# Pool-side ordering of the constant-row copies before the attention loop, and the waits ahead of the LayerNorm apply for the next pair

A Trainium2 kernel in raw Bass, reviewed for correctness before it was run.

## The reference

~~~python
import numpy as np
import jax
import jax.numpy as jnp
def _softmax(x, axis=-1):
    return jax.nn.softmax(x, axis=axis)
def _gelu(x):
    return jax.nn.gelu(x, approximate=True)
def _silu(x):
    return jax.nn.silu(x)
def _sigmoid(x):
    return jax.nn.sigmoid(x)
def _layernorm(x, axis=-1, eps=1e-05):
    m = jnp.mean(x, axis=axis, keepdims=True)
    v = jnp.var(x, axis=axis, keepdims=True)
    return (x - m) / jnp.sqrt(v + eps)
def _scatter_add(tgt, idx, src, axis=0):
    return tgt.at[idx].add(src)
def _segment_sum(src, seg, n):
    return jax.ops.segment_sum(src, seg, n)
kernel_name = 'mk_early_fusion_d1_tok_img4096_r4_9c5c8c'
def setup_inputs(seed: int=0):
    np.random.seed(seed)
    _w = jnp.asarray
    def _rec_inputs():
        import jax
        import jax.numpy as jnp
        _rk = jax.random.key(seed)
        x = -0.00348982 + 0.707501 * jax.random.normal(jax.random.fold_in(_rk, 1), (16, 128, 64, 2), jnp.float32)
        txt = 6.73332e-06 + 0.02 * jax.random.normal(jax.random.fold_in(_rk, 2), (16, 77, 1024), jnp.float32)
        return (x, txt)
    x, txt = _rec_inputs()
    def _L0_tok_setup():
        import jax, jax.numpy as jnp
        import numpy as np
        H, N, S, CH, LEN = (128, 64, 128, 1, 1024)
        def _s4d_kernel(log_dt, C, B, inv_A_real, A_imag, L):
            dt = jnp.exp(log_dt)
            Cc = C[..., 0] + 1j * C[..., 1]
            Bc = B[..., 0] + 1j * B[..., 1]
            A = -jnp.exp(inv_A_real) + 1j * A_imag
            rep = H // A.shape[0]
            A = jnp.tile(A, (rep, 1))
            Bc = jnp.tile(Bc, (rep, 1))
            dtA = A * dt[:, None]
            Cc = Bc[None, :, :] * Cc
            Cc = Cc * (jnp.exp(dtA) - 1.0) / A
            ell = jnp.arange(L, dtype=jnp.float32)
            V = jnp.exp(dtA[:, :, None] * ell)
            K = 2.0 * jnp.einsum('chn,hnl->chl', Cc, V).real
            return K.astype(jnp.float32)
        key = jax.random.key(seed)
        k1, k2 = jax.random.split(key, 2)
        log_dt = jax.random.uniform(k1, (H,), minval=float(np.log(0.001)), maxval=float(np.log(0.1))).astype(jnp.float32)
        inv_A_real = jnp.full((S, N), float(np.log(0.5)), dtype=jnp.float32)
        A_imag = jnp.tile((np.pi * jnp.arange(N, dtype=jnp.float32))[None, :], (S, 1))
        B = jnp.stack([jnp.ones((S, N), jnp.float32), jnp.zeros((S, N), jnp.float32)], axis=-1)
        C = (jax.random.normal(k2, (CH, H, N, 2)) * 0.5 ** 0.5).astype(jnp.float32)
        return {'log_dt': log_dt, 'C': C, 'B': B, 'inv_A_real': inv_A_real, 'A_imag': A_imag, 'L': LEN}
    _L0_tok_all = _L0_tok_setup()
    _L0_tok_in = {k: v for k, v in _L0_tok_all.items() if k in ('log_dt', 'B', 'inv_A_real', 'A_imag')}
    del _L0_tok_all
    def _L0_attn_setup():
        import math
        import jax, jax.numpy as jnp
        import numpy as np
        NUM_HEADS = 32
        HIDDEN = 1024
        HEAD_DIM = HIDDEN // NUM_HEADS
        NEG_INF = -1e+30
        def _alibi_slopes(n: int) -> jnp.ndarray:
            cp2 = 2 ** math.floor(math.log2(n))
            base = 2.0 ** (-2.0 ** (-(math.log2(cp2) - 3)))
            slopes = base ** np.arange(1, cp2 + 1, dtype=np.float64)
            if cp2 != n:
                extra_base = 2.0 ** (-2.0 ** (-(math.log2(2 * cp2) - 3)))
                rem = min(cp2, n - cp2)
                extra = extra_base ** np.arange(1, 1 + 2 * rem, 2, dtype=np.float64)
                slopes = np.concatenate([slopes, extra])
            return jnp.asarray(slopes, dtype=jnp.float32)
        key = jax.random.key(seed)
        k1, k2, k3 = jax.random.split(key, 3)
        B, S = (2, 512)
        hidden_states = jax.random.normal(k1, (B, S, HIDDEN), dtype=jnp.float32)
        Wqkv = jax.random.normal(k2, (HIDDEN, NUM_HEADS * HEAD_DIM + 2 * HEAD_DIM), dtype=jnp.float32) * 0.02
        Wo = jax.random.normal(k3, (HIDDEN, HIDDEN), dtype=jnp.float32) * 0.02
        return {'hidden_states': hidden_states, 'Wqkv': Wqkv, 'Wo': Wo}
    _L0_attn_all = _L0_attn_setup()
    _L0_attn_in = {k: v for k, v in _L0_attn_all.items() if k in ('Wqkv', 'Wo')}
    del _L0_attn_all
    def _L0_ffn_setup():
        import jax, jax.numpy as jnp
        import numpy as np
        SCALING = 32.0 / 16.0
        key = jax.random.key(seed)
        ks = jax.random.split(key, 7)
        B, T, D, O, R, E = (4, 512, 1024, 1024, 16, 8)
        x = jax.random.normal(ks[0], (B, T, D), dtype=jnp.float32)
        base_W = jax.random.normal(ks[1], (O, D), dtype=jnp.float32) * D ** (-0.5)
        base_b = jax.random.normal(ks[2], (O,), dtype=jnp.float32) * 0.01
        router_W = jax.random.normal(ks[3], (2 * E - 1, D), dtype=jnp.float32) * D ** (-0.5)
        router_b = jax.random.normal(ks[4], (2 * E - 1,), dtype=jnp.float32) * 0.01
        A = jax.random.normal(ks[5], (E, R, D), dtype=jnp.float32) * D ** (-0.5)
        Bm = jax.random.normal(ks[6], (E, O, R), dtype=jnp.float32) * R ** (-0.5)
        assigned_idx = 0
        others = [i for i in range(E) if i != assigned_idx]
        expert_map = jnp.array([assigned_idx] * E + others, dtype=jnp.int32)
        return {'x': x, 'base_W': base_W, 'base_b': base_b, 'router_W': router_W, 'router_b': router_b, 'A': A, 'B': Bm, 'expert_map': expert_map}
    _L0_ffn_all = _L0_ffn_setup()
    _L0_ffn_in = {k: v for k, v in _L0_ffn_all.items() if k in ('base_W', 'base_b', 'router_W', 'router_b', 'A', 'B', 'expert_map')}
    del _L0_ffn_all
    return {'x': x, 'txt': txt, 'L0_tok_log_dt': _L0_tok_in['log_dt'], 'L0_tok_B': _L0_tok_in['B'], 'L0_tok_inv_A_real': _L0_tok_in['inv_A_real'], 'L0_tok_A_imag': _L0_tok_in['A_imag'], 'L0_attn_Wqkv': _L0_attn_in['Wqkv'], 'L0_attn_Wo': _L0_attn_in['Wo'], 'L0_ffn_base_W': _L0_ffn_in['base_W'], 'L0_ffn_base_b': _L0_ffn_in['base_b'], 'L0_ffn_router_W': _L0_ffn_in['router_W'], 'L0_ffn_router_b': _L0_ffn_in['router_b'], 'L0_ffn_A': _L0_ffn_in['A'], 'L0_ffn_B': _L0_ffn_in['B'], 'L0_ffn_expert_map': _L0_ffn_in['expert_map']}
def reference(x, txt, L0_tok_log_dt, L0_tok_B, L0_tok_inv_A_real, L0_tok_A_imag, L0_attn_Wqkv, L0_attn_Wo, L0_ffn_base_W, L0_ffn_base_b, L0_ffn_router_W, L0_ffn_router_b, L0_ffn_A, L0_ffn_B, L0_ffn_expert_map):
    import jax
    import jax.numpy as jnp
    def _L0_tok_ref(log_dt, C, B, inv_A_real, A_imag, L):
        import jax, jax.numpy as jnp
        import numpy as np
        H, N, S, CH, LEN = (128, 64, 128, 1, 1024)
        def _s4d_kernel(log_dt, C, B, inv_A_real, A_imag, L):
            dt = jnp.exp(log_dt)
            Cc = C[..., 0] + 1j * C[..., 1]
            Bc = B[..., 0] + 1j * B[..., 1]
            A = -jnp.exp(inv_A_real) + 1j * A_imag
            rep = H // A.shape[0]
            A = jnp.tile(A, (rep, 1))
            Bc = jnp.tile(Bc, (rep, 1))
            dtA = A * dt[:, None]
            Cc = Bc[None, :, :] * Cc
            Cc = Cc * (jnp.exp(dtA) - 1.0) / A
            ell = jnp.arange(L, dtype=jnp.float32)
            V = jnp.exp(dtA[:, :, None] * ell)
            K = 2.0 * jnp.einsum('chn,hnl->chl', Cc, V).real
            return K.astype(jnp.float32)
        return _s4d_kernel(log_dt, C, B, inv_A_real, A_imag, L)
    def _L0_attn_ref(hidden_states, Wqkv, Wo):
        import math
        import jax, jax.numpy as jnp
        import numpy as np
        NUM_HEADS = 32
        HIDDEN = 1024
        HEAD_DIM = HIDDEN // NUM_HEADS
        NEG_INF = -1e+30
        def _alibi_slopes(n: int) -> jnp.ndarray:
            cp2 = 2 ** math.floor(math.log2(n))
            base = 2.0 ** (-2.0 ** (-(math.log2(cp2) - 3)))
            slopes = base ** np.arange(1, cp2 + 1, dtype=np.float64)
            if cp2 != n:
                extra_base = 2.0 ** (-2.0 ** (-(math.log2(2 * cp2) - 3)))
                rem = min(cp2, n - cp2)
                extra = extra_base ** np.arange(1, 1 + 2 * rem, 2, dtype=np.float64)
                slopes = np.concatenate([slopes, extra])
            return jnp.asarray(slopes, dtype=jnp.float32)
        B, S, H = hidden_states.shape
        nH, d = (NUM_HEADS, HEAD_DIM)
        scale = d ** (-0.5)
        qkv = hidden_states @ Wqkv
        q = qkv[..., :nH * d].reshape(B, S, nH, d)
        k = qkv[..., nH * d:nH * d + d]
        v = qkv[..., nH * d + d:]
        scores = jnp.einsum('bqhd,bkd->bhqk', q, k) * scale
        pos_q = jnp.arange(S)[:, None]
        pos_k = jnp.arange(S)[None, :]
        slopes = _alibi_slopes(nH)
        alibi = slopes[:, None, None] * (pos_k - pos_q).astype(jnp.float32)
        causal = pos_k <= pos_q
        scores = jnp.where(causal[None, None], scores + alibi[None], NEG_INF)
        probs = jax.nn.softmax(scores, axis=-1)
        attn = jnp.einsum('bhqk,bkd->bqhd', probs, v).reshape(B, S, H)
        return attn @ Wo
    def _L0_ffn_ref(x, base_W, base_b, router_W, router_b, A, B, expert_map):
        import jax, jax.numpy as jnp
        import numpy as np
        SCALING = 32.0 / 16.0
        E = A.shape[0]
        base_out = jnp.einsum('btd,od->bto', x, base_W) + base_b
        logits = jnp.einsum('btd,nd->btn', x, router_W) + router_b
        probs = jax.nn.softmax(logits, axis=-1)
        topk_p, topk_i = jax.lax.top_k(probs, E)
        mapped = expert_map[topk_i]
        onehot = (mapped[..., None] == jnp.arange(E)).astype(x.dtype)
        w = jnp.einsum('btk,btke->bte', topk_p, onehot)
        h = jnp.einsum('btd,erd->bter', x, A)
        lora = jnp.einsum('bter,eor->bto', h * w[..., None], B) * SCALING
        return base_out + lora
    h = _L0_tok_ref(L0_tok_log_dt, x, L0_tok_B, L0_tok_inv_A_real, L0_tok_A_imag, 1024)
    h = jnp.concatenate([h, txt], axis=1)
    h = h + _L0_attn_ref(_layernorm(h, axis=-1), L0_attn_Wqkv, L0_attn_Wo)
    h = h + _L0_ffn_ref(_layernorm(h, axis=-1), L0_ffn_base_W, L0_ffn_base_b, L0_ffn_router_W, L0_ffn_router_b, L0_ffn_A, L0_ffn_B, L0_ffn_expert_map)
    return h
_drawn_inputs = setup_inputs
def setup_inputs(seed=0):
    import zlib
    import numpy as np
    out = dict(_drawn_inputs(seed))
    spreads = {'L0_tok_inv_A_real': (-0.6931471824645996, 0.2)}
    factors = {'L0_ffn_base_b': 8.0, 'L0_ffn_router_b': 5.312}
    for name, (base, spread) in spreads.items():
        noise = np.random.default_rng([zlib.crc32(name.encode()), seed]).standard_normal(out[name].shape)
        drawn = base * np.exp(spread * noise) if base else spread * noise
        out[name] = jnp.asarray(drawn.astype(out[name].dtype))
    for name, factor in factors.items():
        out[name] = (out[name] * factor).astype(out[name].dtype)
    return out
~~~

## The kernel before

This version failed with a data race:

~~~text
RaceCondition: Serialization hazard (Pool instruction with Q7 core 0 reading SBUF partitions 96-111 then Pool instruction with Q7 core 6 reading SBUF partitions 96-111): the earlier instruction is Pool instruction #33 and engine Pool is only synchronized with Pool instructions through #32 when the current instruction issues; two Q7 cores both reading, or both writing, the same 16 SBUF partitions at the same time can corrupt data and hang the Pool engine (seen on trn2 hardware). Make the Pool engine wait for the earlier instruction's completion before it issues the current one.
Earlier instruction:
I-5458 :  PL TensorCopy out=[dt.float32r@Qs_set+629760:[[6560, 4], [1, 6560]]] in=[dt.float32@crow_set+80640:[[840, 4], [1, 16], [0, 410]]]  update:S[rows_ready]++1
Current instruction:
I-5460 :  PL TensorScalarPtr wait:S[rstd_ready]>=2 out=[dt.float32@ht_set:[[4096, 128], [1, 1024]]] in=[dt.float32@ht_set:[[4096, 128], [1, 1024]], dt.float32@mv_set:[[8, 128], [1, 1]], dt.float32@rstd_set:[[4, 128], [1, 1]]] op0=AluOpType.subtract reverse0=False op1=AluOpType.mult reverse1=False apply_transpose=False is_tensor_scalar_addr=False is_scalar_tensor_tensor=False is_tensor_tensor_scan=False negate_second_output=False  update:S[xn_ready]++1
~~~

Parts that the change does not touch are left out, as marked.

~~~python
import math
from contextlib import ExitStack
import numpy as np
import concourse.bass as bass
from concourse import mybir
F32, F32R, I32 = mybir.dt.float32, mybir.dt.float32r, mybir.dt.int32
ALU, ACT, AX = mybir.AluOpType, mybir.ActivationFunctionType, mybir.AxisListType
SEQS, CH, STATES = 16, 128, 64
TXT, DM = 77, 1024
S = CH + TXT
TOK = SEQS * S
HEADS, HD = 32, 32
KC = DM // 128
EXPERTS, RANK, ROUTES = 8, 16, 15
ER = EXPERTS * RANK
EPS = 1e-5
AH = DM // 128
ROUND = 1.5 * 2.0 ** 23
TWO_PI = 6.28318
HCH = 16
MIX_STEPS = CH // HCH
QRING = 3
PAIRS = SEQS // 2
PT = 2 * S
SLOTS = 9
BANKS = 3
GH = 8
UNITS = 8
TILES = [(0, 0, CH), (0, CH, TXT), (1, 0, CH), (1, CH, TXT)]
FULL = TOK // 128
REST = TOK - FULL * 128
RSQRT_GUESS = float(0x5F3759DF)
NEWTON = 3
# ... lines 34 to 62 left out
RSQRT_LINKS = 1 + 3 * NEWTON
# ... lines 64 to 85 left out
def mixer_block(nc, ctx, io, W):
    def sb(name, shape, dt=F32):
        return ctx.enter_context(nc.sbuf_tensor(name, shape, dt))
    def sem(name):
        return ctx.enter_context(nc.semaphore(name))
# ... lines 91 to 96 left out
    Q = sb("Q", [128, QRING, HCH, 128])
    X, X2 = sb("X", [128, 2, HCH, AH, SEQS]), sb("X2", [128, 2, HCH, AH, SEQS])
    Y = sb("Y", [128, HCH, 128])
    stage = sb("w_stage", [128, 2, DM])
    BANKS_STEP = HCH // 4
    ps = [ctx.enter_context(nc.psum_tensor(f"mix_ps{i}", [128, 4, 128], F32)) for i in range(2 * BANKS_STEP)]
# ... lines 103 to 112 left out
    LDT_IAR, BRE, BIM, AIM = par[:, 0:2], par[:, 2], par[:, 3], par[:, 4]
# ... lines 114 to 116 left out
    PIECES = KC + 1
# ... lines 118 to 120 left out
    STORED_STEP = 16 * AH
    LOADS = 8
    with nc.Block() as block:
# ... lines 124 to 195 left out
        @block.gpsimd
        def _(pool):
            def turns(step):
                hs = slice(step * HCH, (step + 1) * HCH)
                if step >= 1:
                    pool.wait_ge(frac_ready, step)
                nc.gpsimd.tensor_tensor(turn_b[:], TURNS[:, hs].unsqueeze(2).to_broadcast((128, HCH, 128)),
                                        bvals[:].unsqueeze(1).to_broadcast((128, HCH, 128)), ALU.mult).then_inc(turns_ready, 1)
            def lo_piece(k):
                pool.wait_ge(w_hi, k + 1)
                nc.gpsimd.tensor_tensor(piece(W["wq_lo"], k), stage[:, k % 2, :], piece(W["wq_hi"], k).bitcast(F32), ALU.subtract).then_inc(w_lo, 1)
            pool.wait_ge(loaded, 16 * LOADS)
            pool.wait_ge(base_turns, 1)
            turns(0)
            for step in range(MIX_STEPS):
                hs = slice(step * HCH, (step + 1) * HCH)
                if step + 1 < MIX_STEPS:
                    turns(step + 1)
                pool.wait_ge(tab_ready, 1 if step < MIX_STEPS // 2 else 2)
                if step >= 2:
                    pool.wait_ge(mix_done, (step - 1) * BANKS_STEP)
                nc.gpsimd.tensor_tensor(X2[:, step % 2], xim[:, hs].unsqueeze(2).to_broadcast((128, HCH, AH, SEQS)),
                                        G2[:, hs].unsqueeze(3).to_broadcast((128, HCH, AH, SEQS)), ALU.mult).then_inc(x2_ready, 1)
# ... lines 219 to 221 left out
            lo_piece(PIECES - 1)
            pool.wait_ge(w_lo, PIECES)
        @block.vector
        def _(dve):
# ... lines 226 to 334 left out
def attention_block(nc, ctx, io, W):
    def sb(name, shape, dt=F32):
        return ctx.enter_context(nc.sbuf_tensor(name, shape, dt))
    def pb(name, shape):
        return ctx.enter_context(nc.psum_tensor(name, shape, F32))
    def sem(name):
        return ctx.enter_context(nc.semaphore(name))
# ... lines 342 to 349 left out
    QR = 3 * HD + 4
# ... lines 351 to 356 left out
    P = sb("P", [128, 2, GH, CH + S])
    nmax, den, rden = (sb(n, [128, 2, 2, 2, 4]) for n in ("nmax", "den", "rden"))
    PTR = sb("PTR", [128, 2, GH, S + TXT])
# ... lines 360 to 368 left out
    xn_ready = sem("xn_ready")
    rstd_ready = sem("rstd_ready")
    main_done, main_hi, main_read = sem("main_done"), sem("main_hi"), sem("main_read")
    ln_turned, ln_hi, ln_read = sem("ln_turned"), sem("ln_hi"), sem("ln_read")
# ... lines 373 to 379 left out
    wo_loaded = [sem(f"wo_loaded{i}") for i in range(KC + 1)]
    rows_ready = sem("rows_ready")
    wo_hi, wo_lo = sem("wo_hi"), sem("wo_lo")
    SCALE = HD ** -0.5
    STACKS = 3
    MAIN = [("q", 0), ("q", 1), ("q", 2), "kv", ("q", 3), ("q", 4), ("q", 5), ("q", 6), ("q", 7)]
    Q_SLOT = [MAIN.index(("q", k)) for k in range(KC)]
    KV_SLOT = MAIN.index("kv")
    MAIN_BANK = [0, 1, 0, 1, 0, 1, 0, 1, 2]
    VT_BANK = 2
    V_SLOT = 6
    LN_SLOT = SLOTS - 1
    APPLY_SLOTS = [5, 6]
    LN_AT, LN_BANK, FIRST_BANK = [0, 1, 3, 4, 6, 8, 10, 12], [0, 1, 0, 1, 1, 1, 1, 1], [i % BANKS for i in range(KC)]
# ... lines 394 to 404 left out
    ACT_TURNS = [3, 7]
# ... lines 406 to 411 left out
    SCORE_SLOT = [5, 6, 7, 8, 9, 10, 11, 12]
# ... lines 413 to 417 left out
    WO_PIECES = KC + 1
    SPLIT_AT = [1, 2, 3, 4] + [32, 33, 34, 35, 44]
    LO_AFTER = 2
# ... lines 421 to 444 left out
    with nc.Block() as block:
# ... lines 446 to 479 left out
                            load_wo(k)
                    if last is None and slot == 2:
                        for q in att_stored:
                            sp.wait_ge(q, 16 * UNITS // 2)
                        for t in range(2):
                            sp.dma_start(W["at"][:, t], io["att_dram"].rearrange("(k p) t -> p k t", p=128)[:, :, t * 128:(t + 1) * 128]).then_inc(W["a_loaded"][t], 16)
                    if last is None and slot == 5:
                        sp.wait_ge(wo_lo, 5)
                        load_wo(8)
                    if main is not None and slot >= 1 and isinstance(MAIN[slot - 1], tuple):
                        stack_q(p, MAIN[slot - 1][1])
                    if slot == 0 and not first:
                        stack_q(p - 1, 7)
                    if aj is not None:
                        store_att(*aj)
            for s in range(4):
                load_h(0, s)
            sp.dma_start(mask[:], io["mask"]).then_inc(const_loaded, 16)
            sp.dma_start(crow[96:100, :], io["rows"]).then_inc(const_loaded, 16)
            visit(body)(sp)
            for s in att_stored:
                sp.wait_ge(s, 16 * PAIRS * UNITS // 2)
            for s in W["a_loaded"]:
                sp.wait_ge(s, 16)
        @block.tensor
        def _(pe):
            def scores(p, j, i):
                g, b = j // 2, j % 2
                if i == 0:
                    for q in q_stacked:
                        pe.wait_ge(q, 16 * STACKS * (4 * p + g + 1))
                    if j == 0:
                        pe.wait_ge(main_read, SLOTS * p + KV_SLOT + 1)
                    if isinstance(p, int) and p + j == 0:
                        pe.wait_ge(rows_ready, 3)
                n = 64 * p + 8 * j + i
                wait_count(pe, scores_biased, n - 1)
                bank, q = sc[i % 2], Qs[0:QR, g % 2, i, b * S:(b + 1) * S]
                nc.tensor.matmul(bank[:, 0:CH], q[:, 0:CH], Ks[0:QR, g // 2, b, 0:CH], start=True, stop=True)
                nc.tensor.matmul(bank[0:TXT, CH:CH + S + 1], q[:, CH:S], Ks[0:QR, g // 2, b, :],
                                 start=True, stop=True).then_inc(scores_done, 1)
            def turn(p, j, i):
                if i % 4 == 0:
                    pe.wait_ge(probs_ready, 16 * p + 2 * j + i // 4 + 1)
                if i >= 2:
                    wait_turned(pe, p, j, i - 2)
                elif not isinstance(p, int) or p + j > 0:
                    wait_turned(pe, *((p, j - 1) if j else (p - 1, UNITS - 1)), i + GH - 2)
                bank, src = pt[i % 2], P[:, j % 2, i, :]
                nc.tensor.transpose(bank[:, 0:CH], src[:, 0:CH], ident[:])
                nc.tensor.transpose(bank[:, CH:S], src[0:TXT, CH:2 * CH], ident[0:TXT, 0:TXT])
                nc.tensor.transpose(bank[0:TXT, S:S + TXT], src[0:TXT, 2 * CH:CH + S],
                                    ident[0:TXT, 0:TXT]).then_inc(transposed, 1)
            def values(p, j):
                b, o = j % 2, av
                wait_turned(pe, p, j, GH - 1)
                wait_count(pe, att_copied, 8 * p + j)
                if j == 0:
                    pe.wait_ge(vt_read, p + 1)
                for q in range(4):
                    rows = slice(32 * q, 32 * q + 32)
                    nc.tensor.matmul(o[rows, 0:2 * S], V0[:, b, :], PT0[:, j % 2, q:q + 5:4, :], start=True, stop=False)
                for q in range(4):
                    rows = slice(32 * q, 32 * q + 32)
                    last = nc.tensor.matmul(o[rows, 0:2 * S].rearrange("p (c t) -> p c t", c=2)[:, :, CH:S],
                                            V1[0:TXT, b, :], PT1[0:TXT, j % 2, q:q + 5:4, :], start=False, stop=True)
                last.then_inc(av_done, 1)
            def three(out, w, cols, i):
                for m, (a, x) in enumerate(((0, 0), (0, 1), (1, 0))):
                    last = nc.tensor.matmul(out, w[a][:, i, cols], xT[x][:, i, :], start=(i == 0 and m == 0),
                                            stop=(i == KC - 1 and m == 2))
                return last
            def turn_ln(p, i):
                banks = banks_of(p)
                if i == 0:
                    pe.wait_ge(xn_ready, 4 * p + 4)
                if banks[i] in banks[:i]:
                    pe.wait_ge(ln_read, KC * p + max(k for k in range(i) if banks[k] == banks[i]) + 1)
                else:
                    wait_count(pe, main_read, SLOTS * p - 2 + banks[i])
                for s, (c, t0, n) in enumerate(TILES):
                    at = c * S + t0
                    last = nc.tensor.transpose(pr[banks[i]][:, at:at + n], ht[0:n, s, i * 128:(i + 1) * 128], ident[0:n, 0:n])
                last.then_inc(ln_turned, 1)
            def turn_v(p):
                wait_apart(pe, main_read, SLOTS * p, const_ready)
                for c in range(2):
                    nc.tensor.transpose(pr[VT_BANK][:, 64 * c:64 * c + HD], vT[96:128, c * S:c * S + CH], ident[96:128, 96:128])
                    last = nc.tensor.transpose(pr[VT_BANK][0:TXT, 64 * c + HD:64 * c + 2 * HD],
                                               vT[96:128, c * S + CH:(c + 1) * S], ident[96:128, 96:128])
                last.then_inc(vt_turned, 1)
            def main_step(p, slot, what, i):
                if i == 0:
                    if slot == V_SLOT:
                        turn_v(p)
                    if slot == 0:
                        pe.wait_ge(ln_read, KC * p + last_in(banks_of(p), 0) + 1)
                    elif slot == 1:
                        pe.wait_ge(ln_read, KC * p + KC)
                    elif slot == SLOTS - 1:
                        pe.wait_ge(vt_read, p + 1)
                    else:
                        pe.wait_ge(main_read, SLOTS * p + slot - 1)
                if slot == 0 and i > last_in(banks_of(p), 0):
                    pe.wait_ge(ln_read, KC * p + i + 1)
                out = pr[MAIN_BANK[slot]][:, 0:PT]
                if what == "kv":
                    last = three(out, wkv, slice(0, 128), i)
                else:
                    last = three(out, wq, slice(128 * what[1], 128 * what[1] + 128), i)
                if i == KC - 1:
                    last.then_inc(main_done, 1)
            def body(p, first, last):
                for slot, main, sj, tj, aj in slots(p, first, last):
                    for i in range(GH):
                        if sj is not None:
                            scores(*sj, i)
                        turning = tj if i >= 4 else aj
                        if turning is not None:
                            turn(*turning, (i + 4) % GH)
                        if main is not None:
                            main_step(p, slot, main, i)
                        chunk, pair = ln_chunk(slot, i, 0), ln_pair(p, slot, first, last)
                        if chunk is not None and pair is not None:
                            turn_ln(pair, chunk)
                        if i == 6 and aj is not None:
                            values(*aj)
            pe.wait_ge(const_ready, 1)
            for i in range(KC):
                turn_ln(0, i)
            visit(body)(pe)
        @block.scalar
        def _(act):
            def exp_head(p, j, i):
                act.wait_ge(scores_biased, 64 * p + 8 * j + i + 1)
                for t, (rows, cols) in enumerate(((slice(0, CH), slice(0, CH)), (slice(0, TXT), slice(CH, CH + S)))):
                    at = (rows, j % 2, i // 4, t, slice(i % 4, i % 4 + 1))
                    last = nc.scalar.activation(P[rows, j % 2, i, cols], P[rows, j % 2, i, cols], ACT.Exp, scale=-1.0,
                                                bias=nmax[at], accum_out=den[at])
                last.then_inc(exp_done, 1)
            def hi_ln(p, i):
                act.wait_ge(ln_turned, KC * p + i + 1)
                nc.scalar.activation(xT[0][:, i, :], pr[banks_of(p)[i]][:, 0:PT], ACT.Copy).then_inc(ln_hi, 1)
            def hi_part(p, slot):
                what, src = MAIN[slot], pr[MAIN_BANK[slot]]
                act.wait_ge(main_done, SLOTS * p + slot + 1)
                if what == "kv":
                    wait_count(act, scores_done, 64 * p)
                    if isinstance(p, int) and p == 0:
                        act.wait_ge(rows_ready, 2)
                    for v in range(2):
                        nc.scalar.activation(Ks[0:96, v, :, 0:S], src[0:96, 0:PT].rearrange("p (b t) -> p b t", b=2), ACT.Copy)
                    nc.scalar.activation(vT[96:128, :], src[96:128, 0:PT], ACT.Copy).then_inc(main_hi, 1)
                else:
                    k = what[1]
                    wait_count(act, q_stacked[k % 2], 16 * STACKS * (4 * p + k // 2))
                    nc.scalar.activation(q_hi[:, k % 2, :], src[:, 0:PT], ACT.Copy, scale=-SCALE).then_inc(main_hi, 1)
            def copy_turned(p, j, i):
                act.wait_ge(transposed, 64 * p + 8 * j + i + 1)
                if i == ACT_TURNS[0]:
                    wait_count(act, av_done, 8 * p + j - 1)
                nc.scalar.activation(PTR[:, j % 2, i, :], pt[i % 2][:, 0:S + TXT], ACT.Copy).then_inc(pT_act, 1)
            def body(p, first, last):
                for slot, main, sj, tj, aj in slots(p, first, last):
                    for i in range(GH):
                        if i == 0 and slot == 0 and not first:
                            hi_part(p - 1, SLOTS - 1)
                        if i == 0 and slot >= 1 and main is not None:
                            hi_part(p, slot - 1)
                        chunk, pair = ln_chunk(slot, i, 1), ln_pair(p, slot, first, last)
                        if chunk is not None and pair is not None:
                            hi_ln(pair, chunk)
                        if sj is not None:
                            exp_head(*sj, i)
                        k = wo_piece(last, slot, i)
                        if k is not None:
                            act.wait_ge(wo_loaded[k], 16)
                            nc.scalar.activation(part_of(W["wq_hi"], k), ht[:, k % 4, :], ACT.Copy).then_inc(wo_hi, 1)
                        turning = tj if i >= 4 else aj
                        if turning is not None and (i + 4) % GH in ACT_TURNS:
                            copy_turned(*turning, (i + 4) % GH)
                        if i == 6 and aj is not None:
                            q, j = aj
                            act.wait_ge(av_done, 8 * q + j + 1)
                            wait_count(act, att_stored[j % 2], 16 * (4 * q + j // 2))
                            nc.scalar.activation(att[:, j % 2].rearrange("p c t -> p (c t)"), av[:, 0:2 * S], ACT.Copy).then_inc(att_copied, 1)
            act.wait_ge(const_ready, 1)
            for i in range(KC):
                hi_ln(0, i)
            visit(body)(act)
        @block.gpsimd
        def _(pool):
            def ln_apply(p, s):
                n = TILES[s][2]
                if s == 0:
                    pool.wait_ge(rstd_ready, p + 1)
                nc.gpsimd.tensor_scalar(ht[0:n, s, :], ht[0:n, s, :], mv[0:n, s, 0:1], rstd[0:n, s:s + 1],
                                        ALU.subtract, ALU.mult).then_inc(xn_ready, 1)
            def body(p, first, last):
                for slot, main, sj, tj, aj in slots(p, first, last):
                    for unit, half in ((tj, 1), (sj, 0)):
                        if half == 0 and last is False and slot in APPLY_SLOTS:
                            for s in range(2):
                                ln_apply(p + 1, 2 * APPLY_SLOTS.index(slot) + s)
                        if unit is None:
                            continue
                        q, j = unit
                        pool.wait_ge(recip_done, 16 * q + 2 * j + half + 1)
                        for t, (n, cols) in enumerate(((CH, slice(0, CH)), (TXT, slice(CH, CH + S)))):
                            w = P[0:n, j % 2, 4 * half:4 * half + 4, cols]
                            r = rden[0:n, j % 2, half, t, :].unsqueeze(2).to_broadcast((n, 4, cols.stop - cols.start))
                            lastp = nc.gpsimd.tensor_tensor(w, w, r, ALU.mult)
                        lastp.then_inc(probs_ready, 1)
            nc.gpsimd.memset(Ks[:].bitcast(F32), 0.0).then_inc(rows_ready, 1)
            pool.wait_ge(rows_ready, 1)
            pool.wait_ge(const_loaded, 32)
            nc.gpsimd.tensor_copy(Ks[96:100], crow[96:100, 16:16 + 4 * (S + 1)].rearrange("p (v b t) -> p v b t", v=2, b=2)).then_inc(rows_ready, 1)
            nc.gpsimd.tensor_copy(Qs[96:100].rearrange("p s h t -> p (s h) t"),
                                  crow[96:100, 0:16].unsqueeze(2).to_broadcast((4, 16, PT))).then_inc(rows_ready, 1)
            visit(body)(pool)
        RECIP_AT = (5, 2)
        LO_AT, KV_LO_AT = 1, 3
        STATS_AT, RSTD_RATE = 14, 1
        CHAINS = 8 + 4 + RSQRT_LINKS
        @block.vector
        def _(dve):
            v = nc.vector
            def bias_head(p, j, i):
                wait_apart(dve, scores_done, 64 * p + 8 * j + i + 1, const_loaded, 32)
                for t, (n, cols, m) in enumerate(((CH, slice(0, CH), slice(CH, 2 * CH)), (TXT, slice(CH, CH + S), slice(0, S)))):
                    lastv = v.tensor_tensor_reduce(P[0:n, j % 2, i, cols], sc[i % 2][0:n, cols], mask[0:n, m], 1.0, 3.0e38,
                                                   ALU.add, ALU.min, nmax[0:n, j % 2, i // 4, t, i % 4:i % 4 + 1])
                lastv.then_inc(scores_biased, 1)
            def recip(p, j, half):
                dve.wait_ge(exp_done, 64 * p + 8 * j + 4 * half + 4)
                v.reciprocal(rden[:, j % 2, half], den[:, j % 2, half]).then_inc(recip_done, 1)
            def copy_turned(p, j, i):
                dve.wait_ge(transposed, 64 * p + 8 * j + i + 1)
                if i == 0:
                    wait_count(dve, av_done, 8 * p + j - 1)
                v.tensor_copy(PTR[:, j % 2, i, :], pt[i % 2][:, 0:S + TXT]).then_inc(pT_copied, 1)
            def lo_ln(p, i):
                dve.wait_ge(ln_hi, KC * p + i + 1)
                v.tensor_tensor(xT[1][:, i, :], pr[banks_of(p)[i]][:, 0:PT], xT[0][:, i, :].bitcast(F32), ALU.subtract).then_inc(ln_read, 1)
            def lo_part(p, slot):
                what, src = MAIN[slot], pr[MAIN_BANK[slot]]
                dve.wait_ge(main_hi, SLOTS * p + slot + 1)
                if what == "kv":
                    rows = src[HD:2 * HD, 0:PT].rearrange("p (b t) -> p b t", b=2)
                    for var in range(2):
                        at = Ks[HD:2 * HD, var, :, 0:S]
                        lastv = v.tensor_tensor(at, rows, at.bitcast(F32), ALU.subtract)
                    lastv.then_inc(main_read, 1)
                else:
                    k = what[1]
                    v.scalar_tensor_tensor(out=q_lo[:, k % 2, :], in0=src[:, 0:PT], scalar=-SCALE,
                                           in1=q_hi[:, k % 2, :].bitcast(F32), op0=ALU.mult, op1=ALU.subtract).then_inc(main_read, 1)
            def copy_v(p):
                dve.wait_ge(vt_turned, p + 1)
                wait_count(dve, av_done, 8 * p)
                src = pr[VT_BANK][:, 0:128].rearrange("p (b t d) -> p b t d", b=2, t=2)
                v.tensor_copy(V0[:], src[:, :, 0, :])
                v.tensor_copy(V1[0:TXT], src[0:TXT, :, 1, :]).then_inc(vt_read, 1)
            def ln_stats(p, step, link):
                s, part = step // 3, step % 3
                n = TILES[s][2]
                if part == 0:
                    dve.wait_ge(h_loaded[s], 16 * (p + 1))
                if part < 2:
                    link.issued(v.bn_stats(stats[0:n, s, part, :], ht[0:n, s, 512 * part:512 * part + 512]))
                else:
                    link.wait(apart=True)
                    link.issued(v.bn_aggr(mv[0:n, s, :], stats[0:n, s].rearrange("p a b -> p (a b)")))
            def ln_rstd(step, link):
                link.wait()
                if step == 0:
                    link.issued(v.tensor_scalar(veps[:], mv[:, :, 1], EPS, None, ALU.add))
                elif step < RSQRT_LINKS:
                    link.issued(rsqrt_step(nc, step - 1, rstd[:], veps[:], rtmp[:]))
                else:
                    rsqrt_step(nc, step - 1, rstd[:], veps[:], rtmp[:]).then_inc(rstd_ready, 1)
            def ln_apply(s):
                n = TILES[s][2]
                if s == 0:
                    dve.wait_ge(rstd_ready, 1)
                v.tensor_scalar(ht[0:n, s, :], ht[0:n, s, :], mv[0:n, s, 0:1], rstd[0:n, s:s + 1],
                                ALU.subtract, ALU.mult).then_inc(xn_ready, 1)
            def body(p, first, last):
                link = Chain(dve, chain, CHAINS * (p + 1) if last is False else 0, const_ready)
                for slot, main, sj, tj, aj in slots(p, first, last):
                    for i in range(GH):
                        chunk, pair = ln_chunk(slot, i, 2), ln_pair(p, slot, first, last)
                        if chunk is not None and pair is not None:
                            lo_ln(pair, chunk)
                        if sj is not None:
                            bias_head(*sj, i)
                        if i == LO_AT and slot == 0 and not first:
                            lo_part(p - 1, SLOTS - 1)
                        if i == (KV_LO_AT if MAIN[slot - 1] == "kv" else LO_AT) and slot >= 1 and main is not None:
                            lo_part(p, slot - 1)
                        if i == 2 and slot == V_SLOT and main is not None:
                            copy_v(p)
                        k = wo_piece(last, slot, i, LO_AFTER)
                        if k is not None:
                            dve.wait_ge(wo_hi, k + 1)
                            v.tensor_tensor(part_of(W["wq_lo"], k), ht[:, k % 4, :], part_of(W["wq_hi"], k).bitcast(F32),
                                            ALU.subtract).then_inc(wo_lo, 1)
                        if i == RECIP_AT[1] and tj is not None:
                            recip(*tj, 1)
                        if i == RECIP_AT[0] and sj is not None:
                            recip(*sj, 0)
                        if last is False:
                            turn = GH * slot + i
                            if STATS_AT <= turn < STATS_AT + 12:
                                ln_stats(p + 1, turn - STATS_AT, link)
                            for step in range(RSQRT_LINKS + 1):
                                if turn == STATS_AT + 12 + step // RSTD_RATE:
                                    ln_rstd(step, link)
                        turning = tj if i >= 4 else aj
                        if turning is not None and (i + 4) % GH not in ACT_TURNS:
                            copy_turned(*turning, (i + 4) % GH)
            v.memset(den[:], 1.0)
            v.memset(mv[:], 1.0)
            for bank in pt:
                v.memset(bank[:, 0:S + TXT], 0.0)
            dve.wait_ge(const_loaded, 32)
            link = Chain(dve, chain, met=const_ready)
            v.memset(PTR[:, 0, 0, 0:1], 0.0).then_inc(const_ready, 1)
            for step in range(12):
                ln_stats(0, step, link)
            for step in range(RSQRT_LINKS + 1):
                ln_rstd(step, link)
            for s in range(4):
                ln_apply(s)
            for i in range(KC):
                lo_ln(0, i)
            visit(body)(dve)
def mlp_block(nc, ctx, io, W):
    def sb(name, shape, dt=F32):
        return ctx.enter_context(nc.sbuf_tensor(name, shape, dt))
    def pb(name):
        return ctx.enter_context(nc.psum_tensor(name, [128, 512], F32))
    def sem(name):
        return ctx.enter_context(nc.semaphore(name))
    ident = W["ident"]
    ARW = 144
    PIECES = KC + 2
    COLS = ARW + DM
    CHUNKS = [(0, 390), (390, 780), (780, COLS)]
    w_hi, w_lo = sb("w2_hi", [128, KC, COLS], F32R), sb("w2_lo", [128, KC, COLS], F32R)
    def w2_part(w, k):
        if k < KC:
            return w[:, k, ARW:COLS]
        half = (k - KC) * KC // 2
        return w[:, half:half + KC // 2, 0:ARW]
    RING = 3
    RESIDUAL_AFTER = 4
    stage = sb("w2_stage", [128, RING, DM])
    def part(hi_lo, off, n, w):
        return [t[:, off:off + n * w].rearrange("p (k m) -> p k m", k=n) for t in hi_lo]
    early = (W["wq_hi"], W["wq_lo"])
    wo, wB = part(early, 0, KC, DM), part(early, KC * DM, 1, DM)
    w2 = (w_hi, w_lo)
    def staged(k):
        if k < KC:
            return stage[:, k % RING, 0:DM]
        return stage[:, k % RING, 0:KC * ARW // 2].rearrange("p (k m) -> p k m", m=ARW)
    base_b, rout_b = sb("base_b", [128, DM]), sb("rout_b", [128, ROUTES])
    emap, emapf, sel_map = sb("emap", [128, ROUTES], I32), sb("emapf", [128, ROUTES]), sb("sel_map", [128, EXPERTS, ROUTES])
    at, a_loaded = W["at"], W["a_loaded"]
    aT = [sb("aT_hi", [128, 2, KC, 128], F32R), sb("aT_lo", [128, 2, KC, 128], F32R)]
    h2 = sb("h2", [128, 2, DM])
    xn = sb("xn", [128, DM])
    xT = [sb("x2T_hi", [128, KC, 128], F32R), sb("x2T_lo", [128, KC, 128], F32R)]
    stats, mv, rstd, rtmp, veps = sb("stats2", [128, 2, 6]), sb("mv2", [128, 2]), sb("rstd2", [128, 1]), sb("rtmp2", [128, 1]), sb("veps2", [128, 1])
    lg, m8, nm = sb("lg", [128, ROUTES]), sb("m8", [128, 8]), sb("nm", [128, 1])
    ex, e8, er, dn, rd = sb("ex", [128, ROUTES]), sb("e8", [128, 8]), sb("er", [128, ROUTES]), sb("dn", [128, 1]), sb("rd", [128, 1])
    w8 = sb("w8", [128, EXPERTS])
    z, wsel = xn[:, 0:ER], xn[:, ER:ER + EXPERTS * ROUTES].rearrange("p (e r) -> p e r", e=EXPERTS)
    zT = [sb("zT_hi", [128, 128], F32R), sb("zT_lo", [128, 128], F32R)]
    wo_ps, x_ps, base_ps = [pb("wo0"), pb("wo1")], [pb("x0"), pb("x1")], [pb(f"b{i}") for i in range(len(CHUNKS))]
    ar_ps, z_ps = base_ps[0], pb("zp")
    OUT_AT = [(max(lo, ARW) - lo, slice(max(lo, ARW) - ARW, hi - ARW)) for lo, hi in CHUNKS]
    const_loaded, w_loaded = sem("mlp_const_loaded"), [sem(f"w2_loaded{i}") for i in range(RING)]
    hi_split, lo_split = sem("w2_hi_done"), sem("w2_lo_done")
    r_loaded = [sem("r_loaded0"), sem("r_loaded1")]
    a_hi, a_lo, wo_done, wo_read = sem("a_hi"), sem("a_lo"), sem("wo_done"), sem("wo_read")
    x_ready, biased = sem("x2_ready"), sem("h2_biased")
    xT_done, xT_hi, xT_lo = sem("x2T_done"), sem("x2T_hi_done"), sem("x2T_lo_done")
    ar_done, logits_ready, exp_ready, z_ready = sem("ar_done"), sem("logits_ready"), sem("router_exp"), sem("z_ready")
    zT_done, zT_hi, zT_lo = sem("zT_done"), sem("zT_hi_done"), sem("zT_lo_done")
    base_done, first_read, out_ready, setup, chain = sem("base_done"), sem("b0_read"), sem("out_ready"), sem("mlp_setup"), sem("mlp_chain")
    out_stored = [sem("out_stored0"), sem("out_stored1")]
    LAST = FULL
    def visit(eng, body):
        size = lambda t: 128 if t < FULL else (REST if t == FULL else 0)
        pairs = (FULL - 2) // 2
        for t in range(2):
            body(t, t % 2, t // 2, 128, 128, 128)
        with eng.Fori(1, pairs) as i:
            for par in range(2):
                body(i * 2 + par, par, i, 128, 128, 128)
        for t in range(2 * pairs, FULL + 1):
            body(t, t % 2, t // 2, size(t), size(t + 1), size(t + 2))
    with nc.Block() as block:
        @block.sync
        def _(sp):
            sp.dma_start(base_b[:], io["base_b"].partition_broadcast(128)).then_inc(const_loaded, 16)
            sp.dma_start(rout_b[:], io["router_b"].partition_broadcast(128)).then_inc(const_loaded, 16)
            sp.dma_start(emap[:], io["expert_map"].partition_broadcast(128)).then_inc(const_loaded, 16)
            def load_att(t, par, n):
                wait_count(sp, a_lo, t - 1)
                sp.dma_start(at[:, par, :, 0:n], io["att_dram"].rearrange("(k p) t -> p k t", p=128)[:, :, bass.ds(t * 128, n)]).then_inc(a_loaded[par], 16)
            def load_res(t, par, n):
                sp.dma_start(h2[0:n, par, :], io["h_dram"][bass.ds(t * 128, n), :]).then_inc(r_loaded[par], 16)
# ... lines 895 to 994 left out
        @block.gpsimd
        def _(pool):
            def add_bias(t, par, n):
                pool.wait_ge(x_ready, t + 1)
                nc.gpsimd.tensor_tensor(h2[0:n, par, :], h2[0:n, par, :], base_b[0:n, :], ALU.add).then_inc(biased, 1)
            def body(t, par, half_t, n, n1, n2):
                if n1:
                    add_bias(t + 1, 1 - par, n1)
            pool.wait_ge(const_loaded, 48)
            add_bias(0, 0, 128)
            visit(pool, body)
        LINKS = (5 + RSQRT_LINKS) + 9
        @block.vector
# ... lines 1008 to 1081 left out
def build(nc, io):
    with ExitStack() as whole:
        W = {"ident": whole.enter_context(nc.sbuf_tensor("ident", [128, 128], F32))}
        for n in ("wq_hi", "wq_lo"):
            W[n] = whole.enter_context(nc.sbuf_tensor(n, [128, (KC + 1) * DM], F32R))
        with ExitStack() as ctx:
            mixer_block(nc, ctx, io, W)
        W["at"] = whole.enter_context(nc.sbuf_tensor("at", [128, 2, KC, 128], F32))
        W["a_loaded"] = [whole.enter_context(nc.semaphore(f"a_loaded{i}")) for i in range(2)]
# ... lines 1091 to 1125 left out
def kernel(**inputs):
# ... lines 1127 to 1151 left out
    for name, a in laid.items():
        a = np.ascontiguousarray(a)
        arrays[f"in_{name}"] = a
        io[name] = nc.dram_tensor(f"in_{name}", a.shape, mybir.dt.from_np(a.dtype), kind="ExternalInput").ap()
    io["h_dram"] = nc.dram_tensor("h_dram", (TOK, DM), F32, kind="Internal").ap()
    io["att_dram"] = nc.dram_tensor("att_dram", (DM, TOK), F32, kind="Internal").ap()
    io["out"] = nc.dram_tensor("out_0", (TOK, DM), F32, kind="ExternalOutput").ap()
# ... lines 1159 to 1162 left out
~~~

## The change

The earlier version let Pool's first LayerNorm apply issue while the copy of the constant rows into `Qs` could still be reading partitions 96-111 on another Q7 core. The change makes Pool wait for all three `rows_ready` increments before it enters the pair loop. The apply itself now waits for the pair's reciprocal standard deviation through `wait_apart`, with the already met `rows_ready` passed as the second semaphore.

~~~diff
--- before.py
+++ after.py
@@ -671,9 +671,9 @@
         def _(pool):
             def ln_apply(p, s):
                 n = TILES[s][2]
                 if s == 0:
-                    pool.wait_ge(rstd_ready, p + 1)
+                    wait_apart(pool, rstd_ready, p + 2, rows_ready, 3)
                 nc.gpsimd.tensor_scalar(ht[0:n, s, :], ht[0:n, s, :], mv[0:n, s, 0:1], rstd[0:n, s:s + 1],
                                         ALU.subtract, ALU.mult).then_inc(xn_ready, 1)
             def body(p, first, last):
                 for slot, main, sj, tj, aj in slots(p, first, last):
@@ -695,8 +695,9 @@
             pool.wait_ge(const_loaded, 32)
             nc.gpsimd.tensor_copy(Ks[96:100], crow[96:100, 16:16 + 4 * (S + 1)].rearrange("p (v b t) -> p v b t", v=2, b=2)).then_inc(rows_ready, 1)
             nc.gpsimd.tensor_copy(Qs[96:100].rearrange("p s h t -> p (s h) t"),
                                   crow[96:100, 0:16].unsqueeze(2).to_broadcast((4, 16, PT))).then_inc(rows_ready, 1)
+            pool.wait_ge(rows_ready, 3)
             visit(body)(pool)
         RECIP_AT = (5, 2)
         LO_AT, KV_LO_AT = 1, 3
         STATS_AT, RSTD_RATE = 14, 1
~~~

## The check

The check is the build for the chip, then a run in the instruction-level simulator with its race detector on. The run must end, and the outputs must be finite and agree with the reference within bounds. The ways it can end:

A. it passes
B. a data race: two accesses to the same memory (SBUF, PSUM or DRAM) that nothing orders, a PSUM bank conflict among them
C. a semaphore race: a wait that different increments can meet, or an increment or clear that is not ordered with a wait and can change what the wait sees
D. deadlock or hang: instructions wait on each other for ever, whether the build finds the cycle, the simulator stops, or the run times out
E. NaN or inf turns up in an output or on the way
F. wrong values: finite, but they differ from the reference by more than the check allows
G. a read of memory that was never written or still holds another tile's data, or an access out of bounds
H. the build refuses the kernel: no space, an operand or instruction that the hardware rules do not allow, or a check of the builder such as low-precision accumulation
I. the chip stops the program with an error

## The review, before the run

**The reported race.** The copy into `Qs[96:100]` is the third increment of `rows_ready`; the memset of `Ks` and the `Ks` copy are the first two. The new `pool.wait_ge(rows_ready, 3)` follows that copy, and Pool itself waits. This is the wait that the printed message asks for: Pool waits for the earlier instruction's completion before it issues the current one. The three increments come before the wait in Pool's own order, so it cannot block. The reported pair is ordered.

**What `wait_apart` does with its count.** The helper's body is not shown, but its other uses fix its meaning.
- `bias_head` passes `64 * p + 8 * j + i + 1` for `scores_done`. `scores` increments that semaphore once per head, so this is exactly the count after head n.
- `turn_v` passes `SLOTS * p` for `main_read`, exactly the count after all earlier pairs.
- The count is therefore literal. The last two arguments name a semaphore that is already met, here `rows_ready` at 3.

**`rstd_ready`: increments against the wait.**
- Only `ln_rstd` increments it, in its last step (`step == RSQRT_LINKS`, which is 10), so once per pair.
- The prologue gives 1, for pair 0.
- `body(p)` with `last is False` gives one more, for pair p+1. It comes at turn 14 + 12 + 10 = 36, which is slot 4, i = 4. After it the count is p + 2.
- Pool calls `ln_apply(p + 1, ...)` at slots 5 and 6. The parameter `p` inside the function is therefore already the next pair.
- The old wait, parameter + 1, came to body p + 2. The failure text agrees: the first apply carried `wait:S[rstd_ready]>=2` and it issued.
- The new wait, parameter + 2, comes to body p + 3. In body 0 it asks for 3 when DVE has produced 2.

**Can DVE produce the third increment without Pool?** It comes from `body(1)` at turn 36, so DVE must first finish `body(0)`.
- At slot 5 Pool runs `ln_apply` ahead of the `probs_ready` work for `sj`. While Pool is stuck, no probabilities of unit (0, 0) are normalised.
- PE's `turn(0, 0, 0)` waits for `probs_ready >= 1`.
- DVE's `copy_turned(0, 0, 0)` waits for `transposed >= 1`, which that PE turn produces.
- Separately, `turn_ln(1, 0)` waits for `xn_ready >= 8`. DVE's prologue supplied 4 and the other 4 are Pool's blocked applies. `hi_ln` and `lo_ln` for pair 1 queue behind it.
- The cycle is closed: Pool waits on DVE's next body, DVE waits on PE, and PE waits on Pool.

The totals agree. Eight pairs give 8 increments of `rstd_ready`, while the apply for pair 7 would ask for 9.

**Checked and found safe.**
- `xn_ready` is 4 per pair, from DVE for pair 0 and Pool afterwards, matching `4 * p + 4`.
- Statistics for `ht` wait on `h_loaded[s]` at `16 * (p + 1)`, unchanged.
- PE still waits `rows_ready` 3 and ACT `rows_ready` 2 before the `Qs` and `Ks` rows are used.
- `mv` is preset to 1.0, so `veps` on rows past 77 is finite.
- No shape, dtype, allocation or arithmetic changes, so the build has nothing new to refuse and values are not affected.
- `rows_ready` is only incremented, never cleared, so using it as the met semaphore is sound.

**Could something else come first?** With Pool stopped, the other engines run only a little past turn 36 of body 0: scores, bias, exponentials and the reciprocal of early units. These have their own waits (`scores_biased`, `scores_done`, `exp_done`), so an earlier race there is unlikely.

**Least trusted place:** `wait_apart(pool, rstd_ready, p + 2, rows_ready, 3)`, whose count is one too high for the argument that `body` passes. The remaining doubt is the hidden body of `wait_apart`.

Chances: A 4%, B 3%, C 1%, D 90%, E 0.5%, F 0.5%, G 0.5%, H 0.5%, I 0%.

Forecast: D.

## The result

The version deadlocked.

~~~text
DeadlockException: Deadlock detected!
simulate(): machine quiescent with 76 timeline(s) still parked — deadlock:
  core 0 I-1006: parked on SemWait { wait: SyncWait { sync_type: semaphore, id: 145, ant_name: Some("scores_done"), wait_mode: sem_ge_imm, wait_value: Some(16), wait_reg: None }, receive_overhead_ns: 0 }
  core 0 I-1564: parked on DeviceAcquire { device: Engine { engine: PE, component: WAIT_STAGE }, role: OTHER, parts: DeviceParts { mask: 65535, mode: 0 } }
  core 0 I-1564: parked on SemWait { wait: SyncWait { sync_type: semaphore, id: 149, ant_name: Some("probs_ready"), wait_mode: sem_ge_imm, wait_value: Some(1), wait_reg: None }, receive_overhead_ns: 29 }
  core 0 I-1565: parked on DeviceAcquire { device: Engine { engine: PE, component: WAIT_STAGE }, role: OTHER, parts: DeviceParts { mask: 65535, mode: 0 } }
  core 0 I-1566: parked on DeviceAcquire { device: Engine { engine: PE, component: WAIT_STAGE }, role: OTHER, parts: DeviceParts { mask: 65535, mode: 0 } }
  core 0 I-1567: parked on DeviceAcquire { device: Engine { engine: PE, component: WAIT_STAGE }, role: OTHER, parts: DeviceParts { mask: 65535, mode: 0 } }
  core 0 I-1568: parked on DeviceAcquire { device: Engine { engine: PE, component: WAIT_STAGE }, role: OTHER, parts: DeviceParts { mask: 65535, mode: 0 } }
  core 0 I-1569: parked on DeviceAcquire { device: Engine { engine: PE, component: WAIT_STAGE }, role: OTHER, parts: DeviceParts { mask: 65535, mode: 0 } }
  core 0 I-1571: parked on DeviceAcquire { device: Engine { engine: PE, component: WAIT_STAGE }, role: OTHER, parts: DeviceParts { mask: 65535, mode: 0 } }
  core 0 I-1572: parked on DeviceAcquire { device: Engine { engine: PE, component: WAIT_STAGE }, role: OTHER, parts: DeviceParts { mask: 65535, mode: 0 } }
  core 0 I-1581: parked on DeviceAcquire { device: Engine { engine: PE, component: WAIT_STAGE }, role: OTHER, parts: DeviceParts { mask: 65
~~~

## The repair

A later version passed the same check. Against the failing version:

~~~diff
--- before.py
+++ after.py
@@ -666,19 +666,19 @@
             act.wait_ge(const_ready, 1)
             for i in range(KC):
                 hi_ln(0, i)
             visit(body)(act)
         @block.gpsimd
         def _(pool):
             def ln_apply(p, s):
                 n = TILES[s][2]
                 if s == 0:
-                    wait_apart(pool, rstd_ready, p + 2, rows_ready, 3)
+                    wait_apart(pool, rstd_ready, p + 1, rows_ready, 3)
                 nc.gpsimd.tensor_scalar(ht[0:n, s, :], ht[0:n, s, :], mv[0:n, s, 0:1], rstd[0:n, s:s + 1],
                                         ALU.subtract, ALU.mult).then_inc(xn_ready, 1)
             def body(p, first, last):
                 for slot, main, sj, tj, aj in slots(p, first, last):
                     for unit, half in ((tj, 1), (sj, 0)):
                         if half == 0 and last is False and slot in APPLY_SLOTS:
                             for s in range(2):
                                 ln_apply(p + 1, 2 * APPLY_SLOTS.index(slot) + s)
                         if unit is None:
~~~

## Why

**The fault.** One number is wrong. Inside Pool's `ln_apply`, the failing version has `wait_apart(pool, rstd_ready, p + 2, rows_ready, 3)`. `body` already passes the next pair: `ln_apply(p + 1, 2 * APPLY_SLOTS.index(slot) + s)`. The first call, in body 0, therefore has argument 1 and asks for `rstd_ready >= 3`.

**What DVE has given by then.** `rstd_ready` is incremented only when `ln_rstd` reaches step `RSQRT_LINKS`, which is 1 + 3 * 3 = 10. The prologue before `visit(body)(dve)` gives 1. `body(0)` runs step 10 at turn 14 + 12 + 10 = 36, which is slot 4, i = 4, and that gives 2. The third increment is at turn 36 of the next body.

**Code order, then who waits.**
- Pool: with `APPLY_SLOTS = [5, 6]`, `ln_apply(1, 0)` stands at slot 5. In that slot it comes before the `probs_ready` work of the `sj` unit. `SCORE_SLOT` begins at 5, so that unit is (0, 0).
- PE: `turn(0, 0, 0)` comes after the scores of unit (0, 0).
- DVE: `copy_turned(0, 0, 0)` comes before turn 36 of the next body.

Pool waits for an increment that DVE makes only in its next body. Before that, DVE must pass `copy_turned(0, 0, 0)`, which waits for `transposed >= 1` from PE. PE must first pass `turn(0, 0, 0)`, which waits for `probs_ready >= 1` from Pool. That increment stands behind Pool's own wait, so the cycle is closed.

**The message.** It shows PE's I-1564 parked on `probs_ready` at wait value 1. The printed wait is `16 * p + 2 * j + i // 4 + 1`, taken only when `i % 4 == 0`. It gives 1 only for p = 0, j = 0, i = 0, so I-1564 belongs to `turn(0, 0, 0)`. The entries I-1565 and on are later PE instructions held at the engine's wait stage.

**The repair.** `p + 2` becomes `p + 1`. Body p then asks for p + 2, exactly what DVE has after turn 36 of that same body. The apply still cannot run before its pair's reciprocal deviation is ready. The cause is removed; the check is not merely silenced.

The rest of the failing change stays in the passing version: `pool.wait_ge(rows_ready, 3)` and the form `wait_apart(..., rows_ready, 3)`. Neither caused the deadlock. The `pool.wait_ge(rows_ready, 3)` line belongs to the earlier Q7 race, where Pool was synchronised only through instruction #32 and the `Qs` copy was #33.

**Not settled.**
- The tool text is cut off, so Pool's own parked entry is not visible.
- The entry I-1006, waiting for `scores_done` at 16, names no engine. The printed `bias_head` would ask for 16 at (0, 1, 7). A wait in the left-out sync lines is another candidate, and the low number, below PE's, fits the sync block.
- The bodies of `slots` and `wait_apart` are left out.
- No run shows whether the `pool.wait_ge(rows_ready, 3)` line alone, with the old `wait_ge` in `ln_apply`, would also have passed (not run).

## On a chip

Yes, by the code: the wait asks for a third increment that cannot be made until Pool moves on, so the engines would stop in the same cycle. The Trainium skill's "Debugging Trainium Hangs" lists unsatisfiable semaphore waits as a cause of hangs, which end as an execution timeout; nothing was run on a chip.

## The review in hindsight

The review named both the fault and the letter. The deciding step was "The parameter `p` inside the function is therefore already the next pair", together with the count of `rstd_ready` at turn 36 of body 0: 2 present against 3 demanded.

It also did not stop at the count. It asked whether DVE could still supply the third increment and followed Pool, PE and DVE round the loop. Its prediction that `turn(0, 0, 0)` would hang on `probs_ready >= 1` is the wait the tool printed.

It read `wait_apart` as taking a literal count, working from `bias_head` and `turn_v` because the helper's body is left out. The repair, which keeps the helper and changes only the number, agrees with that reading. The older failure text, with `wait:S[rstd_ready]>=2` on the first apply, was a sound cross-check that the old count could be met.

No real flaw shows.

## What to carry to other kernels

When a wait is rewritten to add an ordering, recount its threshold separately, using the argument that the caller really passes. Compare it with the number of increments made by that point in the producer's code. If the count is one too high, check whether the producer's next increment comes after work that depends on the waiter; if it does, the wait closes a cycle. An earlier failure text that prints the old wait value on an instruction that issued shows that this count could be met; it does not show that the count was high enough.
